# Message stage of the edge loop: the Scalar engine copies gathered embedding rows into a new per-unit buffer, which the Vector engine's adapt reduction reads

A Trainium2 kernel in raw Bass, reviewed for correctness before it was run.

## The reference

~~~python
import numpy as np
import jax
import jax.numpy as jnp
def _softmax(x, axis=-1):
    return jax.nn.softmax(x, axis=axis)
def _gelu(x):
    return jax.nn.gelu(x, approximate=True)
def _silu(x):
    return jax.nn.silu(x)
def _sigmoid(x):
    return jax.nn.sigmoid(x)
def _layernorm(x, axis=-1, eps=1e-05):
    m = jnp.mean(x, axis=axis, keepdims=True)
    v = jnp.var(x, axis=axis, keepdims=True)
    return (x - m) / jnp.sqrt(v + eps)
def _scatter_add(tgt, idx, src, axis=0):
    return tgt.at[idx].add(src)
def _segment_sum(src, seg, n):
    return jax.ops.segment_sum(src, seg, n)
kernel_name = 'mk_gnn_resnorm_d2_gnn_r32_15f1af'
def setup_inputs(seed: int=0):
    np.random.seed(seed)
    _w = jnp.asarray
    def _rec_inputs():
        import jax
        import jax.numpy as jnp
        _gk = jax.random.key(seed)
        x = -0.0007083 + 1.001 * jax.random.normal(jax.random.fold_in(_gk, 1), (3125, 48), jnp.float32)
        _s = jax.random.randint(jax.random.fold_in(_gk, 2), (50000,), 0, 3125, jnp.int32)
        _d = jax.random.randint(jax.random.fold_in(_gk, 3), (50000,), 0, 3125, jnp.int32)
        _loop = jnp.arange(3125, dtype=jnp.int32)
        src = jnp.concatenate([_s, _d, _loop])
        dst = jnp.concatenate([_d, _s, _loop])
        _o = jnp.argsort(dst, stable=True)
        src = src[_o]
        dst = dst[_o]
        edge_attr_40 = jax.random.uniform(jax.random.fold_in(_gk, 12), (103125, 40), jnp.float32, 0.0, 1)
        edge_weight = jax.random.uniform(jax.random.fold_in(_gk, 14), (103125,), jnp.float32, 0.0, 6.99999)
        node_type_119 = jax.random.randint(jax.random.fold_in(_gk, 15), (3125,), 0, 119, jnp.int32)
        node_vec = jax.random.uniform(jax.random.fold_in(_gk, 16), (3125,), jnp.float32, 0.0, 1.49999)
        return (x, src, dst, edge_attr_40, edge_weight, node_type_119, node_vec)
    x, src, dst, edge_attr_40, edge_weight, node_type_119, node_vec = _rec_inputs()
    def _L0_gnn_setup():
        import jax, jax.numpy as jnp
        import numpy as np
        CUTOFF = 6.0
        LN_EPS = 1e-05
        key = jax.random.key(seed)
        ks = jax.random.split(key, 16)
        N, E, H, R, NEL, G = (50000, 25000, 48, 40, 119, 32)
        inp = {'h': jax.random.normal(ks[0], (N, H), jnp.float32), 'edge_index': jax.random.randint(ks[1], (2, E), 0, N, jnp.int64), 'edge_attr': jax.random.uniform(ks[2], (E, R), jnp.float32), 'distances': jax.random.uniform(ks[3], (E,), jnp.float32) * 7.0, 'atom_z': jax.random.randint(ks[4], (N,), 0, NEL, jnp.int64), 'node_mult': jax.random.uniform(ks[5], (N,), jnp.float32) + 0.5, 'batch': jnp.zeros((N,), jnp.int64), 'W1': jax.random.normal(ks[6], (H, R), jnp.float32) / np.sqrt(R), 'b1': jax.random.normal(ks[7], (H,), jnp.float32) * 0.01, 'W2': jax.random.normal(ks[8], (H, H), jnp.float32) / np.sqrt(H), 'b2': jax.random.normal(ks[9], (H,), jnp.float32) * 0.01, 'emb': jax.random.normal(ks[10], (NEL, G), jnp.float32) * 0.01, 'adaptW': jax.random.normal(ks[11], (G, G), jnp.float32) * 0.01, 'gamma': jnp.ones((H,), jnp.float32), 'beta': jnp.zeros((H,), jnp.float32)}
        return inp
    _L0_gnn_all = _L0_gnn_setup()
    _L0_gnn_in = {k: v for k, v in _L0_gnn_all.items() if k in ('W1', 'b1', 'W2', 'b2', 'emb', 'adaptW', 'gamma', 'beta')}
    del _L0_gnn_all
    def _L1_gnn_setup():
        import jax, jax.numpy as jnp
        import numpy as np
        N_NODES = 50000
        N_EDGES = 50000
        D_IN = 48
        D_OUT = 48
        K = 4
        key = jax.random.key(seed)
        k1, k2, k3, k4, k5 = jax.random.split(key, 5)
        x = jax.random.normal(k1, (N_NODES, D_IN), dtype=jnp.float32)
        edge_index = jax.random.randint(k2, (2, N_EDGES), 0, N_NODES, dtype=jnp.int64)
        weight = jax.random.normal(k3, (K, D_IN, D_OUT), dtype=jnp.float32) * (1.0 / np.sqrt(D_IN))
        bias = jax.random.normal(k4, (D_OUT,), dtype=jnp.float32) * 0.01
        return {'x': x, 'edge_index': edge_index, 'weight': weight, 'bias': bias}
    _L1_gnn_all = _L1_gnn_setup()
    _L1_gnn_in = {k: v for k, v in _L1_gnn_all.items() if k in ('weight', 'bias')}
    del _L1_gnn_all
    return {'x': x, 'src': src, 'dst': dst, 'edge_attr_40': edge_attr_40, 'edge_weight': edge_weight, 'node_type_119': node_type_119, 'node_vec': node_vec, 'L0_gnn_W1': _L0_gnn_in['W1'], 'L0_gnn_b1': _L0_gnn_in['b1'], 'L0_gnn_W2': _L0_gnn_in['W2'], 'L0_gnn_b2': _L0_gnn_in['b2'], 'L0_gnn_emb': _L0_gnn_in['emb'], 'L0_gnn_adaptW': _L0_gnn_in['adaptW'], 'L0_gnn_gamma': _L0_gnn_in['gamma'], 'L0_gnn_beta': _L0_gnn_in['beta'], 'L1_gnn_weight': _L1_gnn_in['weight'], 'L1_gnn_bias': _L1_gnn_in['bias']}
def reference(x, src, dst, edge_attr_40, edge_weight, node_type_119, node_vec, L0_gnn_W1, L0_gnn_b1, L0_gnn_W2, L0_gnn_b2, L0_gnn_emb, L0_gnn_adaptW, L0_gnn_gamma, L0_gnn_beta, L1_gnn_weight, L1_gnn_bias):
    import jax
    import jax.numpy as jnp
    def _L0_gnn_ref(h, edge_index, edge_attr, distances, atom_z, node_mult, batch, W1, b1, W2, b2, emb, adaptW, gamma, beta):
        import jax, jax.numpy as jnp
        import numpy as np
        CUTOFF = 6.0
        LN_EPS = 1e-05
        src, dst = (edge_index[0], edge_index[1])
        N = h.shape[0]
        gate = jax.nn.silu(edge_attr @ W1.T + b1) @ W2.T + b2
        ei = emb[atom_z[src]]
        ej = emb[atom_z[dst]]
        adapt_logit = jnp.sum(ei * (ej @ adaptW.T), axis=-1, keepdims=True)
        gate = gate + adapt_logit
        cw = jnp.where(distances < CUTOFF, 0.5 * (jnp.cos(jnp.pi * distances / CUTOFF) + 1.0), 0.0)
        mj = node_mult[dst]
        msg = gate * h[dst] * (cw * mj)[:, None]
        agg = jax.ops.segment_sum(msg, src, num_segments=N)
        tot = jax.ops.segment_sum(mj, src, num_segments=N)
        agg = agg / jnp.clip(tot, 1e-08, None)[:, None]
        x = h + agg
        mu = jnp.mean(x, axis=-1, keepdims=True)
        var = jnp.mean(jnp.square(x - mu), axis=-1, keepdims=True)
        return (x - mu) / jnp.sqrt(var + LN_EPS) * gamma + beta
    def _L1_gnn_ref(x, edge_index, weight, bias):
        import jax, jax.numpy as jnp
        import numpy as np
        N_NODES = 50000
        N_EDGES = 50000
        D_IN = 48
        D_OUT = 48
        K = 4
        n = x.shape[0]
        row, col = (edge_index[0], edge_index[1])
        ew = (row != col).astype(x.dtype)
        deg = jax.ops.segment_sum(ew, row, num_segments=n)
        dis = jnp.where(deg > 0, jax.lax.rsqrt(deg), 0.0)
        w = -dis[row] * ew * dis[col]
        def prop(h):
            return jax.ops.segment_sum(w[:, None] * h[row], col, num_segments=n)
        tx0 = x
        out = tx0 @ weight[0]
        tx1 = prop(x)
        out = out + tx1 @ weight[1]
        for k in range(2, weight.shape[0]):
            tx2 = 2.0 * prop(tx1) - tx0
            out = out + tx2 @ weight[k]
            tx0, tx1 = (tx1, tx2)
        return out + bias
    edge_index = jnp.stack([src, dst])
    batch0 = jnp.zeros((3125,), jnp.int32)
    x = _layernorm(x + _L0_gnn_ref(x, edge_index, edge_attr_40, edge_weight, node_type_119, node_vec, batch0, L0_gnn_W1, L0_gnn_b1, L0_gnn_W2, L0_gnn_b2, L0_gnn_emb, L0_gnn_adaptW, L0_gnn_gamma, L0_gnn_beta), axis=-1)
    x = _layernorm(x + _L1_gnn_ref(x, edge_index, L1_gnn_weight, L1_gnn_bias), axis=-1)
    return x
_drawn_inputs = setup_inputs
def setup_inputs(seed=0):
    import zlib
    import numpy as np
    out = dict(_drawn_inputs(seed))
    spreads = {'L0_gnn_gamma': (1.0, 0.2), 'L0_gnn_beta': (0.0, 0.1)}
    factors = {'edge_attr_40': 5.791,
     'edge_weight': 4.878,
     'node_vec': 6.257,
     'L0_gnn_W1': 3.373,
     'L0_gnn_b1': 64.0,
     'L0_gnn_W2': 3.22,
     'L0_gnn_b2': 200.0,
     'L0_gnn_emb': 64.0,
     'L0_gnn_adaptW': 64.0,
     'L1_gnn_bias': 8.0}
    for name, (base, spread) in spreads.items():
        noise = np.random.default_rng([zlib.crc32(name.encode()), seed]).standard_normal(out[name].shape)
        drawn = base * np.exp(spread * noise) if base else spread * noise
        out[name] = jnp.asarray(drawn.astype(out[name].dtype))
    for name, factor in factors.items():
        out[name] = (out[name] * factor).astype(out[name].dtype)
    return out
~~~

## The kernel before

This version passed the check below.

Parts that the change does not touch are left out, as marked.

~~~python
from contextlib import ExitStack
import concourse.bass as bass
from concourse import mybir
F32 = mybir.dt.float32
F16 = mybir.dt.float16
BF16 = mybir.dt.bfloat16
I32 = mybir.dt.int32
ALU = mybir.AluOpType
ACT = mybir.ActivationFunctionType
AX = mybir.AxisListType
P = 128
PI = 3.141592653589793
CUTOFF = 6.0
LN_EPS = 1e-5
def gnn_program(nc, x, src, dst, edge_attr, edge_weight, node_type, node_vec, w1t, b1, w2t, b2, embt,
                adaptwt, gamma, beta, cheb_w, cheb_bias, out):
    N, H = x.shape
    E, R = dst.shape[0], w1t.shape[0]
    EMB, NEL = embt.shape
    ORDERS = cheb_w.shape[0]
    NB = -(-N // P)
    LAST = N - (NB - 1) * P
    NPAD = NB * P
    GW = 512
    DG = -(-N // GW)
    BINS = NB * DG
    EP = 125
    NT = E // EP
    BODY = 33
    PC = 17
    GROUPS = 9
    TURNS = NT // BODY
    TILES = [range(4 * g, min(4 * g + 4, BODY)) for g in range(GROUPS)]
    COLS = [range(2 * g, min(2 * g + 2, PC)) for g in range(GROUPS)]
    LOADS = [(0, 6, 3), (6, 12, 6), (12, 17, 9)]
    RING = 11
    HT = 4 * (-(-NT // 4))
    HW = 32
    assert EP * NT == E and TURNS * BODY == NT and BODY % RING == 0
    U = 8
    HALF = U // 2
    SLOTS = 4
    TMAX = -(-(-(-E // P) + NB * max(DG + U - 1, 2 * U)) // U) * U + U
    QMAX = TMAX // U - 1
    TCOLS = U * (-(-(TMAX + HALF) // P // U))
    REC = H + 4
    CW, SLOC, DSTC, DLOC = H, H + 1, H + 2, H + 3
    SELF = 8192.0
    NTAB = 84
    HM, MULT = EMB, EMB + H
    NCH = NB * H
    CUT = 4 * GW
    rec_dram = nc.dram_tensor("rec_sorted", (TMAX * P, REC), F32).ap()
    node_dram = nc.dram_tensor("node_table", (NPAD, NTAB), F32).ap()
    type_dram = nc.dram_tensor("type_table", (NEL, 2 * EMB), F32).ap()
    hist_dram = nc.dram_tensor("hist_row", (1, BINS), F32).ap()
    unit_dram = nc.dram_tensor("unit_row", (1, P * TCOLS // U), I32).ap()
    with ExitStack() as ctx:
        def sb(name, shape, dt=F32):
            return ctx.enter_context(nc.sbuf_tensor(name, shape, dt))
        def sem(name):
            return ctx.enter_context(nc.semaphore(name))
# ... lines 63 to 78 left out
        attr = part(PC * EP)[:2 * R]
        recs = part(BODY * REC)[:EP].rearrange("p (t f) -> p t f", f=REC)
        hid = [part(2 * EP)[:2 * H] for _ in range(2)]
        onehot_bin = [part(-(-BINS // 2)).bitcast(F16)[:EP, :BINS] for _ in range(RING)]
        rank_junk = part(BINS)[:EP]
        pos_f = part(BODY)[:EP]
        pos_i = [part(4).bitcast(I32)[:EP] for _ in range(GROUPS)]
        pad_rec = part(8 * REC)
        iota_bin = part(-(-BINS // 2)).bitcast(F16)[:, :BINS]
        tri_lt = part(P // 2).bitcast(F16)
# ... lines 89 to 111 left out
        sb_first = part(NB)
        sb_i = part(NB).bitcast(I32)
        types = part(NB).bitcast(I32)
        iota_i = part(GW).bitcast(I32)
        tile_i = part(TCOLS).bitcast(I32)
        sb_h = part(HT // 2).bitcast(F16)[:EP]
        dg_h = part(-(-NT // 2)).bitcast(F16)[:EP, :NT]
        type_rows = part(NB * 2 * EMB).rearrange("p (b f) -> p b f", b=NB)
        nodes = part(NB * NTAB).rearrange("p (b f) -> p b f", b=NB)
        emb_rest = part(NB * EMB).rearrange("p (b e) -> p b e", b=NB)
        type_sb = part(2 * EMB)
        embt_sb = part(NEL)
        adaptwt_sb = part(EMB)
        ident = sb("ident", [P, P])
        ident_h = sb("ident_h", [P, P], F16)
        iota_d = sb("iota_d", [P, GW], F16)
        w1_pair = sb("w1_pair", [2 * R, 2 * H])
        w2_pair = sb("w2_pair", [2 * H, 2 * H])
        b1_pair = sb("b1_pair", [2 * H, 1])
        b2_all = sb("b2_all", [P, H])
        gamma_all = sb("gamma_all", [P, H])
        beta_all = sb("beta_all", [P, H])
        bias_all = sb("bias_all", [P, H])
        xs = sb("xs", [P, NB, H])
        mult = sb("mult", [P, NB])
        starts_i = sb("starts_i", [1, NB + 1], I32)
        lasts_i = sb("lasts_i", [1, NB], I32)
        unit_row = sb("unit_row_sb", [1, P * TCOLS // U], I32)
        half_pi = sb("half_pi", [P, 1])
        zeros_h = sb("zeros_h", [P, GW], F16)
        cheb_sb = sb("cheb_sb", [2 * H, ORDERS // 2, H])
        agg = sb("agg", [P, NB, H + 1])
        deg2 = sb("deg2", [P, 2, NB])
        dis = sb("dis", [P, NB])
        stat = sb("stat", [P, NB])
        stat_b = sb("stat_b", [P, NB])
        std = sb("std", [P, NB])
        MID = 2 * U * (REC + NTAB) + HALF * H + U * (4 + P + P // 2 + GW // 2 + 2 * H + 2) + HALF * P // 2 + HALF * 3 * EMB + 3 * NB * EMB // 2
        mid = sb("mid", [P, max(MID, 5 * NCH + 3 * NCH // 2)])
        used = [0]
        def mid_part(n):
            used[0] += n
            return mid[:, used[0] - n:used[0]]
        rin = mid_part(2 * U * REC).rearrange("p (r j f) -> p r j f", r=2, j=U)
        ngath = mid_part(2 * U * NTAB).rearrange("p (r j f) -> p r j f", r=2, j=U)
        gated = mid_part(HALF * H).rearrange("p (j f) -> p j f", j=HALF)
        meta = mid_part(U * 4).rearrange("p (j f) -> p j f", j=U)
        hot_s = mid_part(U * P).rearrange("p (j s) -> p j s", j=U)
        hot_sh = mid_part(U * P // 2).bitcast(F16).rearrange("p (j s) -> p j s", j=U)
        hot_st = mid_part(HALF * P // 2).bitcast(F16).rearrange("p (j s) -> p j s", j=HALF)
        hot_d = mid_part(U * GW // 2).bitcast(F16).rearrange("p (j s) -> p j s", j=U)
        msg_pre = mid_part(U * H).rearrange("p (j s) -> p j s", j=U)
        msg = mid_part(U * (H + 1)).rearrange("p (j s) -> p j s", j=U)
        adapt = mid_part(U)
        adapt_junk = mid_part(HALF * 3 * EMB).rearrange("p (k s e) -> p k s e", k=HALF, s=3)
        emb_parts = mid_part(3 * NB * EMB // 2).bitcast(BF16).rearrange("p (b f) -> p b f", b=NB)
        used[0] = 0
        def node_part(n=NCH):
            return mid_part(n).rearrange("p (b h) -> p b h", b=NB)
        t1, t2, prop, work, square = [node_part() for _ in range(5)]
        parts = mid_part(3 * NCH // 2).bitcast(BF16).rearrange("p (b s h) -> p b s h", b=NB, s=3)
        orders = big[:, :ORDERS * NCH].rearrange("p (b k h) -> p b k h", b=NB, k=ORDERS)
        turned = [big[:2 * H, ORDERS * NCH + j * 2 * P:ORDERS * NCH + (j + 1) * 2 * P].rearrange("p (k n) -> p k n", k=2) for j in range(2)]
        psum = ctx.enter_context(nc.psum_tensor("psum", [P, 8 * GW], F32))
        def bk(b, lo, hi, rows=P):
            return psum[:rows, b * GW + lo:b * GW + hi]
        AGG0 = (DG - 1) * GW + P
        small_loaded = sem("small_loaded")
        edges_loaded = sem("edges_loaded")
        v_step = sem("v_step")
        a_step = sem("a_step")
        g_step = sem("g_step")
        iotas_ready = sem("iotas_ready")
        hots_ready = sem("hots_ready")
        hist_ready = sem("hist_ready")
        own_ready = sem("own_ready")
        hist_folded = sem("hist_folded")
        hist_copied = sem("hist_copied")
        hist_moved = sem("hist_moved")
        starts_ready = sem("starts_ready")
        bcast_ready = sem("bcast_ready")
        units_ready = sem("units_ready")
        units_moved = sem("units_moved")
        type_ready = sem("type_ready")
        type_copied = sem("type_copied")
        type_moved = sem("type_moved")
        types_gathered = sem("types_gathered")
        nodes_ready = sem("nodes_ready")
        nodes_moved = sem("nodes_moved")
        angle_ready = sem("angle_ready")
        sine_ready = sem("sine_ready")
        pad_ready = sem("pad_ready")
        attr_loaded = [sem(f"attr_loaded{s}") for s in range(len(LOADS))]
        hid_ready = sem("hid_ready")
        silu_done = sem("silu_done")
        gate_ready = sem("gate_ready")
        gate_copied = sem("gate_copied")
        bin_hot = sem("bin_hot")
        rank_ready = sem("rank_ready")
        rank_read = sem("rank_read")
        rank_added = sem("rank_added")
        pool_tick = sem("pool_tick")
        scattered = [sem(f"scattered{g}") for g in range(GROUPS)]
        rec_loaded = [sem(f"rec_loaded{s}") for s in range(SLOTS)]
        gathered = [sem(f"gathered{s}") for s in range(SLOTS)]
        recs_in = sem("recs_in")
        rows_in = sem("rows_in")
        meta_ready = sem("meta_ready")
        gated_ready = sem("gated_ready")
        hot_ready = sem("hot_ready")
        hot_turned = sem("hot_turned")
        hot_copied = sem("hot_copied")
        emb_ready = sem("emb_ready")
        adapt_done = sem("adapt_done")
        pre_ready = sem("pre_ready")
        msg_ready = sem("msg_ready")
        summed = sem("summed")
        row_stored_v = sem("row_stored_v")
        row_stored_a = sem("row_stored_a")
        agg_stored = sem("agg_stored")
        var_ready = sem("var_ready")
        std_ready = sem("std_ready")
        split_ready = sem("split_ready")
        prop_ready = sem("prop_ready")
        prop_read = sem("prop_read")
        turn_ready = sem("turn_ready")
        turn_copied = sem("turn_copied")
        proj_ready = sem("proj_ready")
        orders_copied = sem("orders_copied")
        act_tick = sem("act_tick")
        pe_tick = sem("pe_tick")
        sp_tick = sem("sp_tick")
        v_tick = sem("v_tick")
        orders_ready = sem("orders_ready")
        out_ready = sem("out_ready")
        stored = sem("stored")
        def row_of(v):
            return v.rearrange("(a n) -> a n", a=1)
        xb = x[:(NB - 1) * P].rearrange("(b p) h -> p b h", p=P)
        outb = out[:(NB - 1) * P].rearrange("(b p) h -> p b h", p=P)
        SMALL = 12 + ORDERS // 2 + 6
        block = ctx.enter_context(nc.Block())
        @block.sync
        def _(sp):
            sp.dma_start(src_i, src.rearrange("(p t) -> p t", p=EP)).then_inc(edges_loaded, 16)
            sp.dma_start(dst_i, dst.rearrange("(p t) -> p t", p=EP)).then_inc(edges_loaded, 16)
            sp.dma_start(dist, edge_weight.rearrange("(p t) -> p t", p=EP)).then_inc(edges_loaded, 16)
            sp.dma_start(embt_sb[:EMB], embt).then_inc(small_loaded, 16)
            sp.dma_start(adaptwt_sb[:EMB], adaptwt).then_inc(small_loaded, 16)
            sp.dma_start(b2_all[:, :], row_of(b2).to_broadcast([P, H])).then_inc(small_loaded, 16)
            sp.dma_start(gamma_all[:, :], row_of(gamma).to_broadcast([P, H])).then_inc(small_loaded, 16)
            sp.dma_start(beta_all[:, :], row_of(beta).to_broadcast([P, H])).then_inc(small_loaded, 16)
            sp.dma_start(bias_all[:, :], row_of(cheb_bias).to_broadcast([P, H])).then_inc(small_loaded, 16)
            for k in range(ORDERS // 2):
                sp.dma_start(cheb_sb[:, k, :], cheb_w[2 * k:2 * k + 2].rearrange("k i o -> (k i) o")).then_inc(small_loaded, 16)
# ... lines 267 to 293 left out
            with sp.Fori(1, TURNS) as i:
                for s, (lo, hi, used_by) in enumerate(LOADS):
                    sp.wait_ge(hid_ready, (i - 1) * GROUPS + used_by)
                    sp.dma_start(attr[:, lo * EP:hi * EP], edge_attr[bass.ds(i, 1), :, lo * EP:hi * EP].rearrange("i r e -> (i r) e")).then_inc(attr_loaded[s], 16)
            for g in range(GROUPS):
                sp.wait_ge(scattered[g], 16 + 16 * len(TILES[g]) * TURNS)
            turns = sp.value_load(starts_i[0:1, NB:NB + 1], min_val=1, max_val=QMAX)
            halves = rec_dram.rearrange("(k j p) f -> p k j f", p=P, j=HALF)
            def load(k, slot):
                sp.dma_start(rin[:, slot // 2, slot % 2 * HALF:(slot % 2 + 1) * HALF, :],
                             halves[:, bass.ds(k, 1), :, :].rearrange("p k j f -> p (k j) f")).then_inc(rec_loaded[slot], 16)
            def turn_in(q, use, r):
                for h in range(2):
                    sp.wait_ge(msg_ready, q * U + (h + 3) * HALF)
                    sp.sem_inc(sp_tick, 1)
                    load(q * 2 + h + 2, 2 * (1 - r) + h)
                    sp.wait_ge(rec_loaded[2 * (1 - r) + h], use * 16 + 16 * (r + 1))
                    sp.sem_inc(recs_in, 1)
                    sp.wait_ge(gathered[2 * r + h], use * (16 * HALF) + 16 * HALF)
                    sp.sem_inc(rows_in, 1)
            for h in range(2):
                load(h, h)
# ... lines 316 to 327 left out
        def _(gp):
# ... lines 329 to 337 left out
            then_wait(gp.memset(pad_rec, 0.0))
            padv = pad_rec.rearrange("p (k f) -> p k f", f=REC)
            then_wait(gp.memset(padv[:, :, SLOC], -1.0))
            then_wait(gp.memset(padv[:, :, DLOC], SELF))
            then_wait(gp.memset(w1_pair[:, :], 0.0))
            then_wait(gp.memset(w2_pair[:, :], 0.0))
            gp.sem_inc(pad_ready, 1)
            then_wait(gp.iota(iota_i, [[1, GW]], base=0, channel_multiplier=0))
            then_wait(gp.tensor_copy(iota_d[:, :], iota_i))
            then_wait(gp.tensor_copy(iota_bin, iota_i[:, :BINS]))
# ... lines 348 to 363 left out
            for b in range(NB):
                gp.indirect_dma_start(type_rows[:, b, :], None, type_dram, bass.IndirectOffsetOnAxis(ap=types[:, b:b + 1], axis=0)).then_inc(types_gathered, 16)
            for g in range(GROUPS):
                lo, hi = TMAX // 8 * g // GROUPS * 8, TMAX // 8 * (g + 1) // GROUPS * 8
                gp.dma_start(rec_dram[lo * P:hi * P].rearrange("(c p k) f -> p c (k f)", p=P, k=8),
                             pad_rec.unsqueeze(1).to_broadcast([P, (hi - lo) // 8, 8 * REC])).then_inc(scattered[g], 16)
            for g in range(GROUPS):
                gp.wait_ge(scattered[g], 16)
            with gp.Fori(0, TURNS) as i:
                for g in range(GROUPS):
                    gp.wait_ge(gate_copied, i * GROUPS + g + 4)
                    gp.sem_inc(pool_tick, 1)
                    for k, t in enumerate(TILES[g]):
                        gp.indirect_dma_start(rec_dram, bass.IndirectOffsetOnAxis(ap=pos_i[g][:, k:k + 1], axis=0),
                                              recs[:, t, :], None).then_inc(scattered[g], 16)
            gp.wait_ge(nodes_moved, 16)
            gp.wait_ge(starts_ready, 1)
            last = gp.value_load(starts_i[0:1, NB:NB + 1], min_val=1, max_val=QMAX)
            def turn_gathers(q, r):
                for h in range(2):
                    gp.wait_ge(recs_in, q * 2 + h + 1)
                    gp.sem_inc(pool_tick, 1)
                    gp.wait_ge(msg_ready, q * U + (h + 1) * HALF)
                    gp.sem_inc(pool_tick, 1)
                    for j in range(h * HALF, (h + 1) * HALF):
                        gp.indirect_dma_start(ngath[:, r, j, :], None, node_dram, bass.IndirectOffsetOnAxis(ap=rin[:, r, j, DSTC:DSTC + 1].bitcast(I32), axis=0)).then_inc(gathered[2 * r + h], 16)
            with gp.Fori(0, last // 2) as i:
                for r in range(2):
# ... lines 392 to 395 left out
        def _(act):
# ... lines 397 to 402 left out
            act.sem_inc(silu_done, 1)
            act.sem_inc(msg_ready, 2 * U)
            act.wait_ge(iotas_ready, 1)
            act.wait_ge(angle_ready, 1)
            act.activation(tmp_g, tmp_f, ACT.Sin, bias=half_pi[:EP, :], scale=-PI / CUTOFF).then_inc(sine_ready, 1)
            act.wait_ge(type_ready, 1)
            then_wait(act.copy(type_sb[:NEL], bk(0, 0, 2 * EMB, NEL)))
            act.sem_inc(type_copied, 1)
            act.wait_ge(small_loaded, SMALL * 16)
            with act.Fori(0, TURNS) as i:
                for g in range(GROUPS):
                    n1 = len(COLS[g]) * EP
                    act.wait_ge(hid_ready, i * GROUPS + g + 1)
                    act.wait_ge(gate_ready, i * GROUPS + max(g - 1, 0) + 1)
                    act.activation(hid[g % 2][:, :n1], bk(2 + g % 2, 0, n1, 2 * H), ACT.Silu, bias=b1_pair[:, :]).then_inc(silu_done, 1)
            act.sem_inc(row_stored_a, 1)
            act.wait_ge(starts_ready, 1)
            def next_metas(q, h):
                act.wait_ge(recs_in, q * 2 + h + 3)
                act.sem_inc(act_tick, 1)
                act.wait_ge(hot_ready, q * U + (h + 1) * HALF)
                act.sem_inc(act_tick, 1)
                act.copy(meta[:, h * HALF:(h + 1) * HALF, :], rin[:, bass.ds((q + 1) % 2, 1), h * HALF:(h + 1) * HALF, H:].rearrange("p r j f -> p (r j) f")).then_inc(meta_ready, 1)
            for h in range(2):
                act.wait_ge(recs_in, h + 1)
                act.copy(meta[:, h * HALF:(h + 1) * HALF, :], rin[:, 0, h * HALF:(h + 1) * HALF, H:]).then_inc(meta_ready, 1)
            with act.Fori(0, NB) as b:
                q0 = act.value_load(starts_i[0:1, bass.ds(b, 1)], min_val=0, max_val=QMAX - 2)
                ql = act.value_load(lasts_i[0:1, bass.ds(b, 1)], min_val=1, max_val=QMAX - 1)
                def turned_out(q, h):
                    act.wait_ge(hot_ready, q * U + (h + 1) * HALF)
                    act.sem_inc(act_tick, 1)
                    act.copy(hot_s[:, h * HALF:(h + 1) * HALF, :], hot_sh[:, h * HALF:(h + 1) * HALF, :])
                    act.wait_ge(hot_turned, q * 2 + h + 1)
                    act.sem_inc(act_tick, 1)
                    act.wait_ge(emb_ready, q * 2 + h + 1)
                    act.copy(hot_st, bk(7, 0, HALF * P // 2).bitcast(F16).rearrange("p (j s) -> p j s", j=HALF)).then_inc(hot_copied, 1)
                def weigh(q, h):
                    js = range(h * HALF, (h + 1) * HALF)
                    act.wait_ge(pre_ready, q * 2 + h + 1)
                    act.sem_inc(act_tick, 1)
                    r = bass.ds(q % 2, 1)
                    act.copy(msg[:, js[0]:js[-1] + 1, H:], ngath[:, r, js[0]:js[-1] + 1, MULT:MULT + 1].rearrange("p r j f -> p (r j) f"))
                    for j in js:
                        act.activation(msg[:, j, :H], msg_pre[:, j, :], ACT.Copy, scale=rin[:, r, j, CW:CW + 1].rearrange("p r f -> p (r f)")).then_inc(msg_ready, 1)
                turned_out(q0, 0)
                with act.Fori(q0, ql) as q:
                    next_metas(q, 0)
                    turned_out(q, 1)
                    weigh(q, 0)
                    next_metas(q, 1)
                    turned_out(q + 1, 0)
                    weigh(q, 1)
                next_metas(ql, 0)
                turned_out(ql, 1)
                weigh(ql, 0)
                next_metas(ql, 1)
                weigh(ql, 1)
                act.wait_ge(summed, ql * U + 2 * U)
                act.sem_inc(act_tick, 1)
                act.activation(counts[:, bass.ds(b, 1), :CUT].rearrange("p b d -> p (b d)"), psum[:, :CUT], ACT.Copy, scale=0.5,
                               accum_out=deg2[:, 0, bass.ds(b, 1)]).then_inc(row_stored_a, 1)
            for k in range(3):
                act.wait_ge(var_ready, k + 1)
                act.activation(std[:, :], stat[:, :], ACT.Sqrt).then_inc(std_ready, 1)
            act.wait_ge(orders_ready, 1)
            for k, t in enumerate((xs[:, :, :], t1, t2)):
                act.copy(orders[:, :, k, :], t).then_inc(orders_copied, 1)
            for b in range(NB):
                act.wait_ge(turn_ready, b + 1)
                if b >= 2:
                    act.wait_ge(proj_ready, b - 1)
                act.copy(turned[b % 2], bk(5 + b % 2, 0, 2 * P, 2 * H).rearrange("p (k n) -> p k n", k=2)).then_inc(turn_copied, 1)
            act.wait_ge(var_ready, 4)
            act.activation(std[:, :], stat[:, :], ACT.Sqrt).then_inc(std_ready, 1)
        @block.tensor
        def _(pe):
            pe.sem_inc(rank_added, RING)
            pe.sem_inc(emb_ready, 1)
            pe.sem_inc(summed, U)
            pe.wait_ge(iotas_ready, 1)
            pe.wait_ge(small_loaded, SMALL * 16)
            pe.matmul(bk(0, 0, EMB, NEL), embt_sb[:EMB], adaptwt_sb[:EMB], start=True, stop=True)
            pe.transpose(bk(0, EMB, 2 * EMB, NEL), embt_sb[:EMB], ident[:EMB, :EMB]).then_inc(type_ready, 1)
            pe.wait_ge(hots_ready, 1)
            pe.matmul(bk(1, 0, 4 * DG), zeros_h[:, :P], zeros_h[:, :4 * DG], start=True, stop=False, skip_group_check=True)
            with pe.Fori(0, HT // 36) as i:
                for j in range(9):
                    pe.matmul(bk(1, 0, 4 * DG), onehot_sb[:, bass.ds(i * 9 + j, 1), :, :].rearrange("p u b k -> p (u b k)"),
                              onehot_dg[:, :, bass.ds(i * 36 + j * 4, 4)].rearrange("p g t -> p t g"), start=False, stop=False, skip_group_check=True)
            pe.matmul(bk(1, 0, 4 * DG), zeros_h[:, :P], zeros_h[:, :4 * DG], start=False, stop=True, skip_group_check=True).then_inc(hist_ready, 1)
            pe.wait_ge(own_ready, 1)
            pe.matmul(bk(3, 0, DG, HW), fold, hist_part, start=True, stop=True).then_inc(hist_folded, 1)
            pe.wait_ge(starts_ready, 1)
            pe.matmul(bk(0, 0, BINS), ones_row[:1], row_start[:1], start=True, stop=True)
# ... lines 498 to 541 left out
            with pe.Fori(0, NB) as b:
                q0 = pe.value_load(starts_i[0:1, bass.ds(b, 1)], min_val=0, max_val=QMAX - 2)
                ql = pe.value_load(lasts_i[0:1, bass.ds(b, 1)], min_val=1, max_val=QMAX - 1)
                pe.wait_ge(row_stored_v, b + 1)
                pe.wait_ge(row_stored_a, b + 1)
                for g in range(DG):
                    pe.matmul(bk(g, 0, GW), zeros_h[:, :P], zeros_h[:, :], start=True, stop=False, skip_group_check=True)
                def turn(q, h):
                    pe.wait_ge(hot_ready, q * U + (h + 1) * HALF)
# ... lines 551 to 555 left out
                def groups(q):
                    return pe.value_load(unit_row[0:1, bass.ds(q, 1)], min_val=0, max_val=8 ** U - 1)
                def count(q, h, code):
                    for k in range(HALF):
                        j = h * HALF + k
                        pe.wait_ge(hot_ready, q * U + j + 1)
                        column = pe.snap((code // 8 ** (k + (1 - h) * HALF)) % 8, min_val=0, max_val=DG - 1)
                        pe.matmul(psum[:, bass.ds(column * GW, GW)], hot_sh[:, j, :], hot_d[:, j, :], start=False, stop=False, skip_group_check=True)
                def embed(q, h):
                    pe.wait_ge(hot_copied, q * 2 + h + 1)
                    for k in range(HALF):
                        mm = pe.matmul(bk(7, k * 3 * EMB, (k + 1) * 3 * EMB), hot_st[:, k, :],
                                       emb_parts[:, bass.ds(b, 1), :].rearrange("p b e -> p (b e)"), start=True, stop=True)
                    mm.then_inc(emb_ready, 1)
                def add_messages(q, h):
                    for j in range(h * HALF, (h + 1) * HALF):
                        pe.wait_ge(msg_ready, q * U + j + 1 + 2 * U)
                        pe.matmul(psum[:, AGG0:AGG0 + H + 1], hot_s[:, j, :], msg[:, j, :], start=False, stop=False, skip_group_check=True).then_inc(summed, 1)
                turn(q0, 0)
                count(q0, 0, groups(q0))
                embed(q0, 0)
                with pe.Fori(q0, ql) as q:
                    code = groups(q + 1)
                    count(q, 1, code)
# ... lines 580 to 585 left out
                    embed(q + 1, 0)
                count(ql, 1, groups(ql + 1))
                turn(ql, 1)
                add_messages(ql, 0)
                embed(ql, 1)
                add_messages(ql, 1)
            pe.wait_ge(row_stored_v, NB + 1)
            pe.wait_ge(row_stored_a, NB + 1)
            for k in range(1, ORDERS):
                pe.wait_ge(split_ready, k)
                with pe.Fori(0, NB // 5) as i:
                    for j in range(5):
                        pe.wait_ge(prop_read, i * 5 + (k - 1) * NB + j + 1)
                        for s in range(NB):
                            mm = pe.matmul(bk(j, 0, 3 * H), counts[:, s, bass.ds((i * 5 + j) * P, P)], parts[:, s, :, :].rearrange("p s h -> p (s h)"), start=(s == 0), stop=(s == NB - 1))
                        mm.then_inc(prop_ready, 1)
            pe.wait_ge(orders_ready, 1)
# ... lines 603 to 614 left out
        def _(v):
# ... lines 616 to 649 left out
            then_wait(v.tensor_tensor(tmp_i, src_i, dst_i, ALU.is_equal))
            then_wait(v.tensor_scalar(tmp_j, dst_i, GW - 1, None, ALU.bitwise_and))
            then_wait(v.scalar_tensor_tensor(out=aux[:, :, 3], in0=tmp_i, scalar=SELF, in1=tmp_j, op0=ALU.mult, op1=ALU.add))
            v.wait_ge(sine_ready, 1)
# ... lines 654 to 656 left out
            v.wait_ge(types_gathered, NB * 16)
            then_wait(v.tensor_copy(nodes[:, :, :EMB], type_rows[:, :, :EMB]))
            then_wait(v.tensor_copy(emb_rest, type_rows[:, :, EMB:]))
            for k in range(3):
                then_wait(v.tensor_copy(emb_parts[:, :, k * EMB:(k + 1) * EMB], emb_rest))
                if k < 2:
                    then_wait(v.tensor_tensor(emb_rest, emb_rest, emb_parts[:, :, k * EMB:(k + 1) * EMB], ALU.subtract))
            then_wait(v.tensor_tensor(nodes[:, :, HM:HM + H], xs[:, :, :], mult[:, :].unsqueeze(2).to_broadcast([P, NB, H]), ALU.mult))
            then_wait(v.tensor_copy(nodes[:, :, MULT], mult[:, :]))
            v.sem_inc(nodes_ready, 1)
# ... lines 667 to 670 left out
            then_wait(v.tensor_tensor(hist_own.rearrange("p (t g) -> p t g", t=4), bk(1, 0, 4 * DG).rearrange("p (t g) -> p t g", t=4),
                                      hist_mask.unsqueeze(2).to_broadcast([P, 4, DG]), ALU.mult))
            then_wait(v.tensor_reduce(hist_part, hist_own.rearrange("p (t g) -> p g t", t=4), AX.X, ALU.add))
            v.sem_inc(own_ready, 1)
# ... lines 675 to 713 left out
            v.sem_inc(units_ready, 1)
            def gates_out(g):
                ts = TILES[g]
                return v.tensor_tensor(recs[:, ts[0]:ts[-1] + 1, :H], bk(4 + g % 2, 0, len(ts) * H, EP).rearrange("p (k h) -> p k h", h=H),
                                       b2_all[:EP, :].unsqueeze(1).to_broadcast([EP, len(ts), H]), ALU.add)
            with v.Fori(0, TURNS) as i:
                for g in range(GROUPS):
                    ts = TILES[g]
                    for t in ts:
                        v.wait_ge(rank_added, i * BODY + t + 1)
                        v.tensor_scalar(onehot_bin[t % RING], iota_bin[:EP], bin_f[:, bass.ds(i * BODY + t, 1)], None, ALU.is_equal).then_inc(bin_hot, 1)
                    for t in ts:
                        v.wait_ge(rank_ready, i * BODY + t + 1)
                        v.tensor_tensor_reduce(rank_junk, bk(6, 0, BINS, EP), onehot_bin[t % RING], 1.0, 0.0, ALU.mult, ALU.add, pos_f[:, t:t + 1]).then_inc(rank_read, 1)
                        if t == ts[min(1, len(ts) - 1)]:
                            v.wait_ge(gate_ready, i * GROUPS + g + 1)
                            gates_out((g - 1) % GROUPS).then_inc(gate_copied, 1)
                    v.wait_ge(scattered[g], i * (16 * len(ts)) + 16)
                    v.sem_inc(v_tick, 1)
                    v.wait_ge(rank_read, i * BODY + ts[-1] + 1)
                    v.tensor_copy(pos_i[g][:, :len(ts)], pos_f[:, ts[0]:ts[-1] + 1])
                    v.tensor_copy(recs[:, ts[0]:ts[-1] + 1, H:], aux[:, bass.ds(i * BODY + ts[0], len(ts)), :])
            v.wait_ge(gate_ready, TURNS * GROUPS + 1)
            gates_out(GROUPS - 1).then_inc(gate_copied, 1)
            v.wait_ge(gate_copied, TURNS * GROUPS + 3)
            v.sem_inc(row_stored_v, 1)
            def hots(q, h):
                v.wait_ge(summed, q * U + (h + 1) * HALF)
                v.sem_inc(v_tick, 1)
                v.wait_ge(meta_ready, q * 2 + h + 1)
                v.sem_inc(v_tick, 1)
                for j in range(h * HALF, (h + 1) * HALF):
                    v.tensor_scalar(hot_sh[:, j, :], iota_d[:, :P], meta[:, j, SLOC - H:SLOC - H + 1], None, ALU.is_equal)
                    v.tensor_scalar(hot_d[:, j, :], iota_d[:, :], meta[:, j, DLOC - H:DLOC - H + 1], None, ALU.is_equal).then_inc(hot_ready, 1)
            def messages(q, h):
                js = range(h * HALF, (h + 1) * HALF)
                r = bass.ds(q % 2, 1)
                v.wait_ge(rows_in, q * 2 + h + 1)
                v.sem_inc(v_tick, 1)
                v.wait_ge(emb_ready, q * 2 + h + 2)
                v.sem_inc(v_tick, 1)
                for k, j in enumerate(js):
                    v.tensor_tensor_reduce(adapt_junk[:, k, :, :], bk(7, k * 3 * EMB, (k + 1) * 3 * EMB).rearrange("p (s e) -> p s e", s=3),
                                           ngath[:, r, j, :EMB].to_broadcast([P, 3, EMB]), 1.0, 0.0,
                                           ALU.mult, ALU.add, adapt[:, j:j + 1]).then_inc(adapt_done, 1)
                v.wait_ge(adapt_done, q * U + js[-1] + 1 + HALF)
                v.sem_inc(v_tick, 1)
                v.wait_ge(msg_ready, q * U + (h + 1) * HALF + U)
                v.tensor_tensor(gated[:, :, :], rin[:, r, js[0]:js[-1] + 1, :H].rearrange("p r j f -> p (r j) f"),
                                adapt[:, js[0]:js[-1] + 1].unsqueeze(2).to_broadcast([P, HALF, H]), ALU.add).then_inc(gated_ready, 1)
                v.wait_ge(gated_ready, q * 2 + h + 1)
                v.tensor_tensor(msg_pre[:, js[0]:js[-1] + 1, :], gated[:, :, :],
                                ngath[:, r, js[0]:js[-1] + 1, HM:HM + H].rearrange("p r j f -> p (r j) f"), ALU.mult).then_inc(pre_ready, 1)
            v.wait_ge(summed, HALF)
            v.wait_ge(meta_ready, 1)
            for j in range(HALF):
                v.tensor_scalar(hot_sh[:, j, :], iota_d[:, :P], meta[:, j, SLOC - H:SLOC - H + 1], None, ALU.is_equal)
                v.tensor_scalar(hot_d[:, j, :], iota_d[:, :], meta[:, j, DLOC - H:DLOC - H + 1], None, ALU.is_equal).then_inc(hot_ready, 1)
            with v.Fori(0, NB) as b:
                q0 = v.value_load(starts_i[0:1, bass.ds(b, 1)], min_val=0, max_val=QMAX - 2)
                ql = v.value_load(lasts_i[0:1, bass.ds(b, 1)], min_val=1, max_val=QMAX - 1)
                with v.Fori(q0, ql + 1) as q:
                    hots(q, 1)
                    messages(q, 0)
                    hots(q + 1, 0)
                    messages(q, 1)
                v.wait_ge(summed, ql * U + 2 * U)
                v.sem_inc(v_tick, 1)
                v.tensor_scalar(counts[:, bass.ds(b, 1), CUT:].rearrange("p b d -> p (b d)"), psum[:, CUT:NPAD], 0.5, None, ALU.mult, ALU.add,
                                accum_out=deg2[:, 1, bass.ds(b, 1)])
                v.tensor_copy(agg[:, bass.ds(b, 1), :].rearrange("p b h -> p (b h)"), psum[:, AGG0:AGG0 + H + 1]).then_inc(row_stored_v, 1)
            def bc(a):
                return a.unsqueeze(2).to_broadcast([P, NB, H])
            def all_blocks(a):
                return a[:, :].unsqueeze(1).to_broadcast([P, NB, H])
            roots = 0
            def root():
                nonlocal roots
                roots += 1
                v.sem_inc(var_ready, 1)
                v.wait_ge(std_ready, roots)
# ... lines 795 to 822 left out
            for k in range(1, ORDERS):
# ... lines 824 to 830 left out
                with v.Fori(0, NB // 5) as i:
                    for j in range(5):
                        v.wait_ge(prop_ready, i * 5 + (k - 1) * NB + j + 1)
                        v.sem_inc(v_tick, 1)
                        v.tensor_reduce(prop[:, bass.ds(i * 5 + j, 1), :].rearrange("p b h -> p (b h)"),
                                        bk(j, 0, 3 * H).rearrange("p (s h) -> p h s", s=3), AX.X, ALU.add).then_inc(prop_read, 1)
                v.wait_ge(prop_read, k * NB + 5)
# ... lines 838 to 850 left out
def kernel(**inputs):
# ... lines 852 to 860 left out
    for name, turn in plan:
# ... lines 862 to 870 left out
        args.append(nc.dram_tensor(f"in_{name}_dram", a.shape, _mybir.dt.from_np(a.dtype), kind="ExternalInput").ap())
    shape = _np.asarray(inputs["x"]).shape
    args.append(nc.dram_tensor("out_0_dram", shape, F32, kind="ExternalOutput").ap())
# ... lines 874 to 877 left out
~~~

## The change

The adapt reduction on the Vector engine reads each tile's gathered destination embedding straight from the strided, dynamically indexed `ngath` ring. The change adds a compact `query` buffer of U x EMB floats per partition, which the Scalar engine fills half a unit at a time once the gathered rows are in. The Vector engine then waits on `query_ready` instead of `rows_in` and reads `query[:, j, :]` at a static address. The arithmetic is meant to stay the same.

~~~diff
--- before.py
+++ after.py
@@ -145,17 +145,18 @@
         dis = sb("dis", [P, NB])
         stat = sb("stat", [P, NB])
         stat_b = sb("stat_b", [P, NB])
         std = sb("std", [P, NB])
-        MID = 2 * U * (REC + NTAB) + HALF * H + U * (4 + P + P // 2 + GW // 2 + 2 * H + 2) + HALF * P // 2 + HALF * 3 * EMB + 3 * NB * EMB // 2
+        MID = 2 * U * (REC + NTAB) + HALF * H + U * (EMB + 4 + P + P // 2 + GW // 2 + 2 * H + 2) + HALF * P // 2 + HALF * 3 * EMB + 3 * NB * EMB // 2
         mid = sb("mid", [P, max(MID, 5 * NCH + 3 * NCH // 2)])
         used = [0]
         def mid_part(n):
             used[0] += n
             return mid[:, used[0] - n:used[0]]
         rin = mid_part(2 * U * REC).rearrange("p (r j f) -> p r j f", r=2, j=U)
         ngath = mid_part(2 * U * NTAB).rearrange("p (r j f) -> p r j f", r=2, j=U)
         gated = mid_part(HALF * H).rearrange("p (j f) -> p j f", j=HALF)
+        query = mid_part(U * EMB).rearrange("p (j f) -> p j f", j=U)
         meta = mid_part(U * 4).rearrange("p (j f) -> p j f", j=U)
         hot_s = mid_part(U * P).rearrange("p (j s) -> p j s", j=U)
         hot_sh = mid_part(U * P // 2).bitcast(F16).rearrange("p (j s) -> p j s", j=U)
         hot_st = mid_part(HALF * P // 2).bitcast(F16).rearrange("p (j s) -> p j s", j=HALF)
@@ -216,8 +217,9 @@
         gathered = [sem(f"gathered{s}") for s in range(SLOTS)]
         recs_in = sem("recs_in")
         rows_in = sem("rows_in")
         meta_ready = sem("meta_ready")
+        query_ready = sem("query_ready")
         gated_ready = sem("gated_ready")
         hot_ready = sem("hot_ready")
         hot_turned = sem("hot_turned")
         hot_copied = sem("hot_copied")
@@ -436,8 +438,14 @@
                     act.wait_ge(hot_turned, q * 2 + h + 1)
                     act.sem_inc(act_tick, 1)
                     act.wait_ge(emb_ready, q * 2 + h + 1)
                     act.copy(hot_st, bk(7, 0, HALF * P // 2).bitcast(F16).rearrange("p (j s) -> p j s", j=HALF)).then_inc(hot_copied, 1)
+                def queries(q, h):
+                    act.wait_ge(rows_in, q * 2 + h + 1)
+                    act.sem_inc(act_tick, 1)
+                    act.wait_ge(msg_ready, q * U + (h + 1) * HALF + U)
+                    act.sem_inc(act_tick, 1)
+                    act.copy(query[:, h * HALF:(h + 1) * HALF, :], ngath[:, bass.ds(q % 2, 1), h * HALF:(h + 1) * HALF, :EMB].rearrange("p r j f -> p (r j) f")).then_inc(query_ready, 1)
                 def weigh(q, h):
                     js = range(h * HALF, (h + 1) * HALF)
                     act.wait_ge(pre_ready, q * 2 + h + 1)
                     act.sem_inc(act_tick, 1)
@@ -448,16 +456,20 @@
                 turned_out(q0, 0)
                 with act.Fori(q0, ql) as q:
                     next_metas(q, 0)
                     turned_out(q, 1)
+                    queries(q, 0)
                     weigh(q, 0)
                     next_metas(q, 1)
                     turned_out(q + 1, 0)
+                    queries(q, 1)
                     weigh(q, 1)
                 next_metas(ql, 0)
                 turned_out(ql, 1)
+                queries(ql, 0)
                 weigh(ql, 0)
                 next_metas(ql, 1)
+                queries(ql, 1)
                 weigh(ql, 1)
                 act.wait_ge(summed, ql * U + 2 * U)
                 act.sem_inc(act_tick, 1)
                 act.activation(counts[:, bass.ds(b, 1), :CUT].rearrange("p b d -> p (b d)"), psum[:, :CUT], ACT.Copy, scale=0.5,
@@ -747,15 +759,15 @@
                     v.tensor_scalar(hot_d[:, j, :], iota_d[:, :], meta[:, j, DLOC - H:DLOC - H + 1], None, ALU.is_equal).then_inc(hot_ready, 1)
             def messages(q, h):
                 js = range(h * HALF, (h + 1) * HALF)
                 r = bass.ds(q % 2, 1)
-                v.wait_ge(rows_in, q * 2 + h + 1)
+                v.wait_ge(query_ready, q * 2 + h + 1)
                 v.sem_inc(v_tick, 1)
                 v.wait_ge(emb_ready, q * 2 + h + 2)
                 v.sem_inc(v_tick, 1)
                 for k, j in enumerate(js):
                     v.tensor_tensor_reduce(adapt_junk[:, k, :, :], bk(7, k * 3 * EMB, (k + 1) * 3 * EMB).rearrange("p (s e) -> p s e", s=3),
-                                           ngath[:, r, j, :EMB].to_broadcast([P, 3, EMB]), 1.0, 0.0,
+                                           query[:, j, :].unsqueeze(1).to_broadcast([P, 3, EMB]), 1.0, 0.0,
                                            ALU.mult, ALU.add, adapt[:, j:j + 1]).then_inc(adapt_done, 1)
                 v.wait_ge(adapt_done, q * U + js[-1] + 1 + HALF)
                 v.sem_inc(v_tick, 1)
                 v.wait_ge(msg_ready, q * U + (h + 1) * HALF + U)
~~~

## The check

The check is the build for the chip, then a run in the instruction-level simulator with its race detector on. The run must end, and the outputs must be finite and agree with the reference within bounds. The ways it can end:

A. it passes
B. a data race: two accesses to the same memory (SBUF, PSUM or DRAM) that nothing orders, a PSUM bank conflict among them
C. a semaphore race: a wait that different increments can meet, or an increment or clear that is not ordered with a wait and can change what the wait sees
D. deadlock or hang: instructions wait on each other for ever, whether the build finds the cycle, the simulator stops, or the run times out
E. NaN or inf turns up in an output or on the way
F. wrong values: finite, but they differ from the reference by more than the check allows
G. a read of memory that was never written or still holds another tile's data, or an access out of bounds
H. the build refuses the kernel: no space, an operand or instruction that the hardware rules do not allow, or a check of the builder such as low-precision accumulation
I. the chip stops the program with an error

## The review, before the run

**Scheduling between engines (most risk).** The change gives `messages(q, h)` on the Vector engine a new dependency on the Scalar engine. The position of `queries` in the Scalar program therefore matters.

The Scalar order in the loop is `next_metas(q, 0)`, `turned_out(q, 1)`, `queries(q, 0)`, `weigh(q, 0)`. Before `queries(q, 0)` can run, `turned_out(q, 1)` must pass `act.wait_ge(hot_turned, q * 2 + h + 1)`. With h = 1 that is the transpose `turn(q, 1)` on the Tensor engine.

Bank 7 decides what `turn(q, 1)` needs:
- The transposes land in `bk(7, 0, HALF * P // 2)`, columns 0 to 255, which is what `act.copy(hot_st, ...)` reads.
- `embed(q, 0)` writes `bk(7, k * 3 * EMB, (k + 1) * 3 * EMB)`, columns 0 to 383.
- `messages(q, 0)` reads those columns in `tensor_tensor_reduce`, which increments `adapt_done`.
- On the Tensor engine `embed(q, 0)` precedes `turn(q, 1)`. The epilogue shows `turn(ql, 1)` after the embed of half 0.

So `turn(q, 1)` may overwrite bank 7 only after the reductions of `messages(q, 0)`. The body of `turn` is partly left out. However, the earlier version passed the race detector, so that order must exist.

The Vector engine's own wait, `adapt_done >= q * U + js[-1] + 1 + HALF`, implies a seed of HALF. That seed fits a wait of `q * U + (h + 1) * HALF` in `turn`.

With q = 0, U = 8 and HALF = 4:
- Scalar: `turned_out(0, 1)` waits for `hot_turned >= 2`, which is `turn(0, 1)`.
- Tensor: `turn(0, 1)` needs `adapt_done` to reach 8. The seed gives 4, and the other 4 come from `messages(0, 0)`.
- Vector: `messages(0, 0)` waits at `v.wait_ge(query_ready, q * 2 + h + 1)`, that is for 1. Only `queries(0, 0)` raises it, and the Scalar engine reaches that after `turned_out(0, 1)`.

This is a closed cycle of three engines on the first unit of the first block. In the earlier version the Vector engine waited on `rows_in`, raised by the sync engine, so the cycle was open. The second half has the same shape: `turned_out(q + 1, 0)` precedes `queries(q, 1)`, while `turn(q + 1, 0)` needs the reads of `messages(q, 1)`. The epilogue puts `turned_out(ql, 1)` before `queries(ql, 0)` too. Putting each `queries` call ahead of the `turned_out` for the following half would open the cycle.

**`query` reuse.** `queries(q, h)` waits for `msg_ready >= q * U + (h + 1) * HALF + U`. The seed is 2U, so this means `weigh(q - 1, h)` has finished. That follows `pre_ready` and hence the Vector reads of the old `query`. At q = 0, h = 0 it asks for 12 against a seed of 16. Safe.

**`ngath` reads.** The Vector engine still reads columns HM onwards without its own `rows_in` wait. The Scalar engine waits on `rows_in` before the copy that raises `query_ready`, so the order carries through. Reuse of `ngath` by the gathers is still held by `msg_ready`. Safe.

**`query_ready` counts.** There are two increments per unit, numbered by the global q, in the main loop and the epilogue, with no seed. The waits match one for one.

**Shapes and numerics.** `query[:, j, :].unsqueeze(1)` is [P, 1, EMB] and broadcasts to [P, 3, EMB] as before. The copy is fp32 to fp32. No unwritten memory is read.

**Space.** `MID` grows from 8608 to 8864 floats, 1 KiB per partition, above the 7800 of the later view. If `big` is about 160,000 bytes for the counts, the visible total is near 212,000 bytes. The Trainium skill's SBUF page puts usable space at about 208 KiB, or 212,992 bytes. That is close but appears to fit, and `big` itself is left out.

The least trusted place is the order of `turned_out(q, 1)` before `queries(q, 0)`. It stops the run before any value is produced.

A 2%, B 3%, C 1%, D 88%, E 0%, F 1%, G 1%, H 4%, I 0%.

Forecast: D.

## The result

The version deadlocked.

~~~text
DeadlockException: Deadlock detected!
simulate(): machine quiescent with 13 timeline(s) still parked — deadlock:
  core 0 I-2009: parked on DeviceAcquire { device: Engine { engine: PE, component: WAIT_STAGE }, role: OTHER, parts: DeviceParts { mask: 65535, mode: 0 } }
  core 0 I-2009: parked on SemWait { wait: SyncWait { sync_type: semaphore, id: 163, ant_name: Some("adapt_done"), wait_mode: sem_ge_reg, wait_value: None, wait_reg: Some("PE_tmp_1992") }, receive_overhead_ns: 29 }
  core 0 I-2010: parked on DeviceAcquire { device: Engine { engine: PE, component: WAIT_STAGE }, role: OTHER, parts: DeviceParts { mask: 65535, mode: 0 } }
  core 0 I-2011: parked on DeviceAcquire { device: Engine { engine: PE, component: WAIT_STAGE }, role: OTHER, parts: DeviceParts { mask: 65535, mode: 0 } }
  core 0 I-2012: parked on DeviceAcquire { device: Engine { engine: PE, component: WAIT_STAGE }, role: OTHER, parts: DeviceParts { mask: 65535, mode: 0 } }
  core 0 I-2014: parked on DeviceAcquire { device: Engine { engine: PE, component: WAIT_STAGE }, role: OTHER, parts: DeviceParts { mask: 65535, mode: 0 } }
  core 0 I-206: parked on SemWait { wait: SyncWait { sync_type: semaphore, id: 165, ant_name: Some("msg_ready"), wait_mode: sem_ge_reg, wait_value: None, wait_reg: Some("SP_tmp_203") }, receive_overhead_ns: 0 }
  core 0 I-6076: parked on SemWait { wait: SyncWait { sync_type: semaphore, id: 157, ant_name: Some("query_ready"), wait_mode: sem_ge_reg, wait_value: None, wait_reg: Some("DVE_tmp_6073") }, receive_overhead_ns: 11 }
  core 0 I-616: parked on SemWait { wait: SyncWait { sync_type: semaphore, id: 154, ant_name: Some("recs_in"), wait_mode: sem_ge_reg, wait_value: None, wait_reg: Some("Pool_tmp_613") }, receive_overhead_ns: 8 }
  core 0 I-918: parked on SemWait { wait: SyncWait { sync_type: semaphore, id: 160, ant_name: Some("hot_turned"), wait_mode: sem_ge_reg, wait_value: None, wait_reg: Some("Activation_tmp_915") }, receive_overhead_ns: 4 }
  Core 0: ACT waits for PE, PE waits for DVE, DVE waits for ACT.
  The program has branches, so an instruction said to be still to come may never run.
  Core 0: ACT is stuck at I-918 (EventSemaphore, just before kernel.py:441): hot_turned (Sem160) is 1 and must be >= 2. PE I-1847 (Matmult, kernel.py:566) adds 1 on each pass of its loop, and PE is stuck in that loop at I-2009; 3 more instructions would add to it.
[cut]
~~~

## The repair

A later version passed the same check. Against the failing version:

~~~diff
--- before.py
+++ after.py
@@ -450,28 +450,28 @@
                     act.wait_ge(pre_ready, q * 2 + h + 1)
                     act.sem_inc(act_tick, 1)
                     r = bass.ds(q % 2, 1)
                     act.copy(msg[:, js[0]:js[-1] + 1, H:], ngath[:, r, js[0]:js[-1] + 1, MULT:MULT + 1].rearrange("p r j f -> p (r j) f"))
                     for j in js:
                         act.activation(msg[:, j, :H], msg_pre[:, j, :], ACT.Copy, scale=rin[:, r, j, CW:CW + 1].rearrange("p r f -> p (r f)")).then_inc(msg_ready, 1)
                 turned_out(q0, 0)
                 with act.Fori(q0, ql) as q:
                     next_metas(q, 0)
+                    queries(q, 0)
                     turned_out(q, 1)
-                    queries(q, 0)
                     weigh(q, 0)
                     next_metas(q, 1)
+                    queries(q, 1)
                     turned_out(q + 1, 0)
-                    queries(q, 1)
                     weigh(q, 1)
                 next_metas(ql, 0)
+                queries(ql, 0)
                 turned_out(ql, 1)
-                queries(ql, 0)
                 weigh(ql, 0)
                 next_metas(ql, 1)
                 queries(ql, 1)
                 weigh(ql, 1)
                 act.wait_ge(summed, ql * U + 2 * U)
                 act.sem_inc(act_tick, 1)
                 act.activation(counts[:, bass.ds(b, 1), :CUT].rearrange("p b d -> p (b d)"), psum[:, :CUT], ACT.Copy, scale=0.5,
                                accum_out=deg2[:, 0, bass.ds(b, 1)]).then_inc(row_stored_a, 1)
             for k in range(3):
~~~

## Why

The fault is where three of the four new `queries` calls stand in the Scalar engine's program: the two in the loop and the first in the epilogue. In the loop the order is `turned_out(q, 1)`, then `queries(q, 0)`, then `weigh(q, 0)`. `messages` on the Vector engine now opens with `v.wait_ge(query_ready, q * 2 + h + 1)`, and only `queries` raises that semaphore.

The tool says ACT is stuck with `hot_turned` at 1 where it "must be >= 2". In `turned_out` the wait is `q * 2 + h + 1`. The value 2 needs q = 0 and h = 1, so the call is `turned_out(0, 1)`. The epilogue cannot be meant: `ql` is at least 1, and its wait is then at least 4.

In code order the three engines stand as follows:

- **Scalar:** `next_metas(0, 0)` is done. It stands at `turned_out(0, 1)`. The first `queries` call, `queries(0, 0)`, is the next one down, so `query_ready` has never been raised.
- **Tensor:** `turn(q0, 0)` and `embed(q0, 0)` precede the inner loop. `hot_turned` is 1, so one turn has finished. The engine is parked at I-2009 on `adapt_done`, before the increment that the Scalar engine needs.
- **Vector:** `hots(0, 1)` precedes `messages(0, 0)`. The first wait there asks `query_ready` for 1, and the engine is parked on that semaphore at I-6076.

The Scalar engine waits for the Tensor engine's `turn(0, 1)`. The Tensor engine waits for `adapt_done`, which the `tensor_tensor_reduce` of `messages(0, 0)` raises. The Vector engine waits for `queries(0, 0)`, which stands behind the Scalar engine's own wait. The tool prints the same ring: "ACT waits for PE, PE waits for DVE, DVE waits for ACT."

The line that holds the Tensor engine's `adapt_done` wait is left out; by the use of bank 7 it protects that bank. The turned one-hots occupy its columns 0 to 255, and `embed` fills columns 0 to 383, which the reductions read. Before the change `messages` waited on `rows_in`, raised by the sync engine, so no ring existed.

The parked SP wait on `msg_ready` and Pool wait on `recs_in` are followers. `weigh` raises `msg_ready` and lies beyond the stuck call; SP raises `recs_in`.

The repair swaps three pairs and changes nothing else. With `queries(q, 0)` before `turned_out(q, 1)`, `queries(0, 0)` needs `rows_in` at 1 and `msg_ready` at 0 + 4 + 8 = 12, against a seed of 2U = 16. The Vector engine then needs `emb_ready` at 2: the seed of 1 plus `embed(q0, 0)`, whose `hot_copied` came from `turned_out(q0, 0)`. Its reductions raise `adapt_done` by 4, the Tensor engine can turn, and the Scalar engine passes. This is a cure: the waits and buffers are unchanged, and only the program order opens the ring.

The swap of `queries(q, 1)` with `turned_out(q + 1, 0)` and the epilogue swap remove the same shape for later halves. The run stopped before reaching either, and no run with only the first swap is shown. The last `queries(ql, 1)` had no `turned_out` between `next_metas(ql, 1)` and `weigh(ql, 1)` to move ahead of and stays as it was.

The `query` buffer, the larger `MID`, the body of `queries` and the broadcast of `query[:, j, :]` have nothing to do with the failure.

Not settled: the value of the Tensor engine's `adapt_done` wait is in a register, and most of `turn` and the middle of its loop are left out. The seed of HALF on `adapt_done` is inferred from the Vector engine's own wait.

## On a chip

It would hang on a chip too: the ring is made of semaphore waits in the engines' own programs, and nothing else in the shown code raises those counts. The Trainium skill's page "Debugging Trainium Hangs" names an unsatisfiable set of semaphore waits as a cause of kernel hangs, which end in an execution timeout (30 seconds by default). No chip run is shown.

## The review in hindsight

The review was right, and it named the same three engines that the tool printed as the ring, and the semaphores they are parked on. The deciding step was to ask what `turned_out(q, 1)` needs before `queries(q, 0)` can run, and to follow that through bank 7 to the Vector engine's reductions.

The body of `turn` is partly left out, so its wait on `adapt_done` could not be quoted. The review derived it: the turned one-hots overwrite columns that the reductions read, and the earlier version passed the race detector, "so that order must exist". The parked Tensor engine confirms the semaphore. The review's threshold of 8 is consistent with the stop but is not printed.

It then put numbers to the first unit: `hot_turned >= 2`, a seed of 4 on `adapt_done`, and `query_ready` at 1. The tool's "is 1 and must be >= 2" matches the first of these. It also found the other two places of the same shape, and its remedy, each `queries` call ahead of the following `turned_out`, is what the repair does.

## What to carry to other kernels

When a step moves to another engine, its place in that engine's program becomes a dependency on every wait above it. For each new wait, list what the producing engine must pass first, and follow those waits back to see whether one needs the new consumer. Include the waits that protect a shared PSUM bank from being overwritten, since here such a wait closed the ring. Work the first trip with seeds and real counts, then check the second half and the epilogue for the same order.
